# Software-pipeline reorder in the fused TTT + SwiGLU kernel: normalized-input transpose moved to the gate PSUM bank, final residual add moved one step later on the vector engine, and work reordered on the scalar, vector and tensor queues

A Trainium2 kernel in raw Bass, reviewed for correctness before it was run.

## The reference

~~~python
import numpy as np
import jax
import jax.numpy as jnp
def _softmax(x, axis=-1):
    return jax.nn.softmax(x, axis=axis)
def _gelu(x):
    return jax.nn.gelu(x, approximate=True)
def _silu(x):
    return jax.nn.silu(x)
def _sigmoid(x):
    return jax.nn.sigmoid(x)
def _layernorm(x, axis=-1, eps=1e-05):
    m = jnp.mean(x, axis=axis, keepdims=True)
    v = jnp.var(x, axis=axis, keepdims=True)
    return (x - m) / jnp.sqrt(v + eps)
def _scatter_add(tgt, idx, src, axis=0):
    return tgt.at[idx].add(src)
def _segment_sum(src, seg, n):
    return jax.ops.segment_sum(src, seg, n)
kernel_name = 'mk_sandwich_d1_jaxref_r8_a57384'
def setup_inputs(seed: int=0):
    np.random.seed(seed)
    _w = jnp.asarray
    def _L0_attn_setup():
        import jax, jax.numpy as jnp
        import numpy as np
        B, S, D = (8, 256, 128)
        key = jax.random.key(seed)
        k1, k2, k3, k4 = jax.random.split(key, 4)
        x = jax.random.normal(k1, (B, S, D), dtype=jnp.float32)
        W0 = jax.random.normal(k2, (D, D), dtype=jnp.float32) / jnp.sqrt(jnp.float32(D))
        Wkv = jax.random.normal(k3, (2 * D, D), dtype=jnp.float32) / jnp.sqrt(jnp.float32(D))
        bkv = jax.random.normal(k4, (2 * D,), dtype=jnp.float32) * 0.01
        eta = jnp.float32(0.1)
        return {'x': x, 'W0': W0, 'Wkv': Wkv, 'bkv': bkv, 'eta': eta}
    _L0_attn_in = _L0_attn_setup()
    def _L0_ffn_setup():
        import jax, jax.numpy as jnp
        import numpy as np
        DIM = 128
        HIDDEN = 384
        SCALE = 1.0 / 127.0
        def _dequant(w_int, dtype):
            return w_int.astype(dtype) * jnp.asarray(SCALE, dtype)
        key = jax.random.key(seed)
        k_x, k_g, k_u, k_d = jax.random.split(key, 4)
        x = jax.random.normal(k_x, (4, 256, DIM), dtype=jnp.float32)
        w_gate = jax.random.randint(k_g, (HIDDEN, DIM), -127, 128, dtype=jnp.int32)
        w_up = jax.random.randint(k_u, (HIDDEN, DIM), -127, 128, dtype=jnp.int32)
        w_down = jax.random.randint(k_d, (DIM, HIDDEN), -127, 128, dtype=jnp.int32)
        return {'x': x, 'w_gate': w_gate, 'w_up': w_up, 'w_down': w_down}
    _L0_ffn_in = _L0_ffn_setup()
    _d = {'L0_attn_x': _L0_attn_in['x'], 'L0_attn_W0': _L0_attn_in['W0'], 'L0_attn_Wkv': _L0_attn_in['Wkv'], 'L0_attn_bkv': _L0_attn_in['bkv'], 'L0_attn_eta': _L0_attn_in['eta'], 'L0_ffn_w_gate': _L0_ffn_in['w_gate'], 'L0_ffn_w_up': _L0_ffn_in['w_up'], 'L0_ffn_w_down': _L0_ffn_in['w_down']}
    _x0 = _d['L0_attn_x']
    _d['L0_attn_x'] = jax.random.normal(jax.random.fold_in(jax.random.key(seed), 1), (16, 256, 128), dtype=_x0.dtype)
    del _x0
    return _d
def reference(L0_attn_x, L0_attn_W0, L0_attn_Wkv, L0_attn_bkv, L0_attn_eta, L0_ffn_w_gate, L0_ffn_w_up, L0_ffn_w_down):
    def _L0_attn_ref(x, W0, Wkv, bkv, eta):
        import jax, jax.numpy as jnp
        import numpy as np
        B, S, D = (8, 256, 128)
        b, s, d = x.shape
        v = jnp.einsum('bsd,ed->bse', x, Wkv[d:, :]) + bkv[d:]
        scale = 2.0 / (b * d)
        def step(W, inp):
            xt, vt = inp
            y = xt @ W.T
            err = y - vt
            gW = scale * (err.T @ xt)
            return (W - eta * gW, y)
        xs = jnp.swapaxes(x, 0, 1)
        vs = jnp.swapaxes(v, 0, 1)
        _, ys = jax.lax.scan(step, W0, (xs, vs))
        return jnp.swapaxes(ys, 0, 1)
    def _L0_ffn_ref(x, w_gate, w_up, w_down):
        import jax, jax.numpy as jnp
        import numpy as np
        DIM = 128
        HIDDEN = 384
        SCALE = 1.0 / 127.0
        def _dequant(w_int, dtype):
            return w_int.astype(dtype) * jnp.asarray(SCALE, dtype)
        wg = _dequant(w_gate, x.dtype)
        wu = _dequant(w_up, x.dtype)
        wd = _dequant(w_down, x.dtype)
        gate = jnp.einsum('bsd,hd->bsh', x, wg)
        up = jnp.einsum('bsd,hd->bsh', x, wu)
        h = jax.nn.silu(gate) * up
        return jnp.einsum('bsh,dh->bsd', h, wd)
    x = L0_attn_x
    x = x + _layernorm(_L0_attn_ref(_layernorm(x, axis=-1), L0_attn_W0, L0_attn_Wkv, L0_attn_bkv, L0_attn_eta), axis=-1)
    x = x + _layernorm(_L0_ffn_ref(_layernorm(x, axis=-1), L0_ffn_w_gate, L0_ffn_w_up, L0_ffn_w_down), axis=-1)
    return x
_drawn_inputs = setup_inputs
def setup_inputs(seed=0):
    import zlib
    import numpy as np
    out = dict(_drawn_inputs(seed))
    spreads = {}
    factors = {'L0_attn_bkv': 64.0}
    for name, (base, spread) in spreads.items():
        noise = np.random.default_rng([zlib.crc32(name.encode()), seed]).standard_normal(out[name].shape)
        drawn = base * np.exp(spread * noise) if base else spread * noise
        out[name] = jnp.asarray(drawn.astype(out[name].dtype))
    for name, factor in factors.items():
        out[name] = (out[name] * factor).astype(out[name].dtype)
    return out
~~~

## The kernel before

This version passed the check below.

~~~python
from contextlib import ExitStack
import concourse.bass as bass
from concourse import mybir
F32 = mybir.dt.float32
F32R = mybir.dt.float32r
I32 = mybir.dt.int32
ALU = mybir.AluOpType
ACT = mybir.ActivationFunctionType
AX_X = mybir.AxisListType.X
def ttt_swiglu_kernel(nc, x, w0, wkv, bkv, eta, w_gate, w_up, w_down, out):
    BATCH, SEQ, D = x.shape
    HIDDEN = w_gate.shape[0]
    P = 128
    assert D == P and P % BATCH == 0 and HIDDEN % P == 0
    TS = P // BATCH
    CHUNKS = SEQ // TS
    GC = 2
    GROUPS = CHUNKS // GC
    HT = HIDDEN // P
    RING = 3
    assert TS == 8 and HT == 3 and CHUNKS % GC == 0
    EPS = 1e-5
    QSCALE = 1.0 / 127.0
    INV_SQRT_D = float(D) ** -0.5
    NSQ_COLS = P - 2 * BATCH
    MSQ_AT = 2 * BATCH
    HALF = P // 2
    LOADS = [(0, GC), (GC, 4 * GC), (4 * GC, CHUNKS)]
    with ExitStack() as ctx:
        def sb(name, shape, dt=F32):
            return ctx.enter_context(nc.sbuf_tensor(name, shape, dt))
        def psum(name, shape):
            return ctx.enter_context(nc.psum_tensor(name, shape, F32))
        def sem(name):
            return ctx.enter_context(nc.semaphore(name))
        X = sb("X", [P, CHUNKS, D])
        mean_var = sb("mean_var", [P, RING, GC, 2])
        neg_mean = sb("neg_mean", [P, CHUNKS])
        neg_mean_scaled = sb("neg_mean_scaled", [P, CHUNKS])
        rstd1 = sb("rstd1", [P, CHUNKS])
        shift1 = sb("shift1", [P, CHUNKS])
        raw_stats = sb("raw_stats", [P, RING, GC, 6])
        ident = sb("ident", [P, P])
        center = sb("center", [P, P])
        mask_m = sb("mask_m", [P, GC, P])
        mask_n = sb("mask_n", [P, GC, P])
        eps_col = sb("eps_col", [P, GC])
        neg_half = sb("neg_half", [P, GC])
        table_probe = sb("table_probe", [P, GC])
        eta_col = sb("eta_col", [P, 1])
        neg_c = sb("neg_c", [P, 1])
        w0_rows = sb("w0_rows", [P, D])
        wv_rows = sb("wv_rows", [P, D])
        bias = sb("bias", [P, D])
        bias_mean = sb("bias_mean", [P, 1])
        bias_hi = sb("bias_hi", [P, D], F32R)
        bias_lo = sb("bias_lo", [P, D], F32R)
        bias_parts = sb("bias_parts", [P, D], F32R)
        half_ones = sb("half_ones", [P, P], F32R)
        half_ones_f = sb("half_ones_f", [P, P])
        UT = sb("UT", [P, D])
        WvT = sb("WvT", [P, D])
        gate_i = sb("gate_i", [P, HT, D], I32)
        up_i = sb("up_i", [P, HT, D], I32)
        down_i = sb("down_i", [P, HIDDEN], I32)
        gate_f = sb("gate_f", [P, HT, D])
        up_f = sb("up_f", [P, HT, D])
        down_f = sb("down_f", [P, HIDDEN])
        gateT = sb("gateT", [P, HT, P], F32R)
        upT = sb("upT", [P, HT, P], F32R)
        downT = sb("downT", [P, HT, D])
        xn = [sb(f"xn{k}", [P, GC, D]) for k in range(RING)]
        XT = [sb(f"XT{k}", [P, GC, P]) for k in range(RING)]
        TT = [sb(f"TT{k}", [P, GC, P]) for k in range(RING)]
        M = sb("M", [P, GC, P])
        N = sb("N", [P, GC, P])
        Nsq = sb("Nsq", [P, GC, P])
        Qs = sb("Qs", [P, GC, HALF])
        R = sb("R", [P, D])
        E = sb("E", [P, D])
        y = [sb(f"y{k}", [P, GC, D]) for k in range(RING)]
        xn3 = sb("xn3", [P, GC, D])
        x3hi = sb("x3hi", [P, GC * P], F32R)
        x3lo = sb("x3lo", [P, GC * P], F32R)
        silu = [sb(f"silu{t}", [P, GC * P]) for t in range(HT)]
        h = [sb(f"h{t}", [P, GC, P]) for t in range(HT)]
        squares = {i: sb(f"squares{i}", [P, GC, D]) for i in (2, 3, 4)}
        var1 = [sb(f"var1_{k}", [P, GC]) for k in range(RING)]
        meansq = {i: [sb(f"meansq{i}_{k}", [P, GC]) for k in range(RING)] for i in (2, 3, 4)}
        meansq_eps = {i: [sb(f"meansq_eps{i}_{k}", [P, GC]) for k in range(RING)] for i in (2, 3, 4)}
        rstd = {i: [sb(f"rstd{i}_{k}", [P, GC]) for k in range(RING)] for i in (2, 3, 4)}
        ps_tgn = psum("ps_tgn", [P, 4, P])
        ps_pq = psum("ps_pq", [P, 4, P])
        ps_chain = psum("ps_chain", [P, 4, P])
        ps_y = [psum(f"ps_y{j}", [P, 4, P]) for j in range(GC)]
        ps_gate = psum("ps_gate", [P, 4, P])
        ps_up = psum("ps_up", [P, 4, P])
        ps_down = psum("ps_down", [P, 4, P])
        x_loaded = [sem(f"x_loaded{i}") for i in range(len(LOADS))]
        attn_params_loaded = sem("attn_params_loaded")
        ffn_params_loaded = sem("ffn_params_loaded")
        stored = sem("stored")
        consts = sem("consts")
        scaled = sem("scaled")
        setup_psum = sem("setup_psum")
        u_updated = sem("u_updated")
        wv_ready = sem("wv_ready")
        ffn_psum = sem("ffn_psum")
        ffn_float = sem("ffn_float")
        ffn_ready = sem("ffn_ready")
        raw_done, mean_done = sem("raw_done"), sem("mean_done")
        neg_mean_done = sem("neg_mean_done")
        var1_done, rstd1_done, shift1_done = sem("var1_done"), sem("rstd1_done"), sem("shift1_done")
        xn_done = sem("xn_done")
        xt_psum, xt_done = sem("xt_psum"), sem("xt_done")
        gram_psum, m_done, n_done = sem("gram_psum"), sem("m_done"), sem("n_done")
        nsq_psum, nsq_done = sem("nsq_psum"), sem("nsq_done")
        im_done = sem("im_done")
        p_psum, p_added = sem("p_psum"), sem("p_added")
        q_psum, q_done = sem("q_psum"), sem("q_done")
        qq_psum, t_done = sem("qq_psum"), sem("t_done")
        r_psum, r_done = sem("r_psum"), sem("r_done")
        e_psum, e_done = sem("e_psum"), sem("e_done")
        du_psum = sem("du_psum")
        y_psum, y_done = sem("y_psum"), sem("y_done")
        sq_done = {i: sem(f"sq{i}_done") for i in (2, 3, 4)}
        sq_eps_done = {i: sem(f"sq{i}_eps_done") for i in (2, 3, 4)}
        rstd_done = {i: sem(f"rstd{i}_done") for i in (2, 3, 4)}
        x2_done, xn3_done = sem("x2_done"), sem("xn3_done")
        xn3_psum, x3hi_done, x3lo_done = sem("xn3_psum"), sem("x3hi_done"), sem("x3lo_done")
        gate_psum, up_psum = sem("gate_psum"), sem("up_psum")
        silu_done, h_done = sem("silu_done"), sem("h_done")
        down_psum = sem("down_psum")
        out_done = sem("out_done")
        def has(b, off):
            return not isinstance(b, int) or 0 <= b + off < GROUPS
        def at(b, value):
            return isinstance(b, int) and b == value
        def reached(eng, semaphore, value):
            if not isinstance(value, int) or value > 0:
                eng.wait_ge(semaphore, value)
        def run_steps(eng, step, ahead, behind):
            first_full, last_full = behind, GROUPS - 1 - ahead
            rounds = (last_full - first_full + 1) // RING
            for b in range(-ahead, first_full):
                step(b, b % RING)
            with eng.Fori(0, rounds) as i:
                for s in range(RING):
                    step(i * RING + (first_full + s), (first_full + s) % RING)
            for b in range(first_full + RING * rounds, GROUPS + behind):
                step(b, b % RING)
        x_rows = x.rearrange("b (n t) d -> t b n d", t=TS)
        out_rows = out.rearrange("b (n t) d -> t b n d", t=TS)
        block = ctx.enter_context(nc.Block())
        @block.sync
        def _(sp):
            def load_x(i):
                first, end = LOADS[i]
                for t in range(TS):
                    sp.dma_start(X[BATCH * t:BATCH * (t + 1), first:end, :],
                                 x_rows[t, :, first:end, :]).then_inc(x_loaded[i], 16)
            load_x(0)
            sp.dma_start(eta_col[:], eta.partition_broadcast(P)).then_inc(attn_params_loaded, 16)
            sp.dma_start(w0_rows[:], w0).then_inc(attn_params_loaded, 16)
            sp.dma_start(wv_rows[:], wkv[D:2 * D, :]).then_inc(attn_params_loaded, 16)
            sp.dma_start(bias[:], bkv[0, D:2 * D].partition_broadcast(P)).then_inc(attn_params_loaded, 16)
            load_x(1)
            sp.dma_start(gate_i[:], w_gate.rearrange("(t p) d -> p t d", p=P)).then_inc(ffn_params_loaded, 16)
            sp.dma_start(up_i[:], w_up.rearrange("(t p) d -> p t d", p=P)).then_inc(ffn_params_loaded, 16)
            sp.dma_start(down_i[:], w_down).then_inc(ffn_params_loaded, 16)
            load_x(2)
            with sp.Fori(0, GROUPS) as g:
                sp.wait_ge(out_done, g * GC + GC)
                for t in range(TS):
                    sp.dma_start(out_rows[t, :, bass.ds(g * GC, GC), :],
                                 X[BATCH * t:BATCH * (t + 1), bass.ds(g * GC, GC), :]).then_inc(stored, 16)
            sp.wait_ge(stored, 16 * TS * GROUPS)
        @block.gpsimd
        def _(pool):
            g = nc.gpsimd
            g.memset(ident[:], 0.0).then_inc(consts, 1)
            g.memset(mask_m[:], 1.0).then_inc(consts, 1)
            g.memset(mask_n[:], 1.0).then_inc(consts, 1)
            g.memset(eps_col[:], EPS).then_inc(consts, 1)
            g.memset(neg_half[:], -0.5).then_inc(consts, 1)
            g.memset(Nsq[:, :, NSQ_COLS:P], 0.0).then_inc(consts, 1)
            g.memset(half_ones_f[:], 2.0 / P).then_inc(consts, 1)
            pool.wait_ge(consts, 7)
            g.affine_select(out=ident[:], in_=ident[:], compare_op=ALU.not_equal, fill=1.0, base=0,
                            pattern=[[-1, P]], channel_multiplier=1).then_inc(consts, 1)
            v = mask_m[:].rearrange("p c (j i) -> p c j i", i=BATCH)
            g.affine_select(out=v, in_=v, compare_op=ALU.is_gt, fill=0.0, base=0,
                            pattern=[[0, GC], [BATCH, TS], [0, BATCH]], channel_multiplier=-1).then_inc(consts, 1)
            v = mask_n[:].rearrange("p c (j i) -> p c j i", i=BATCH)
            g.affine_select(out=v, in_=v, compare_op=ALU.is_ge, fill=0.0, base=-BATCH,
                            pattern=[[0, GC], [-BATCH, TS], [0, BATCH]], channel_multiplier=1).then_inc(consts, 1)
            def inverse_root(i, c, k):
                pool.wait_ge(sq_done[i], c * GC + GC)
                g.tensor_tensor(meansq_eps[i][k][:], meansq[i][k][:], eps_col[:], ALU.add).then_inc(sq_eps_done[i], 1)
                pool.wait_ge(sq_eps_done[i], c + 1)
                g.tensor_tensor(rstd[i][k][:], meansq_eps[i][k][:], neg_half[:], ALU.pow).then_inc(rstd_done[i], 1)
            def step(b, k):
                k1, k2 = (k - 1) % RING, (k - 2) % RING
                if has(b, -1):
                    inverse_root(2, b - 1, k1)
                if has(b, 3):
                    a = b + 3
                    cols = bass.ds(a * GC, GC)
                    pool.wait_ge(mean_done, a * GC + GC)
                    g.tensor_tensor(var1[k][:], mean_var[:, k, :, 1], eps_col[:], ALU.add).then_inc(var1_done, 1)
                    pool.wait_ge(var1_done, a + 1)
                    g.tensor_tensor(rstd1[:, cols], var1[k][:], neg_half[:], ALU.pow).then_inc(rstd1_done, 1)
                    pool.wait_ge(rstd1_done, a + 1)
                    pool.wait_ge(neg_mean_done, 2 * a + 2)
                    g.tensor_tensor(shift1[:, cols], neg_mean[:, cols], rstd1[:, cols], ALU.mult).then_inc(shift1_done, 1)
                if has(b, -1):
                    inverse_root(3, b - 1, k1)
                if has(b, 2):
                    a = b + 2
                    ident_both = ident[:].unsqueeze(1).to_broadcast([P, GC, P])
                    pool.wait_ge(m_done, a + 1)
                    g.tensor_tensor(TT[k1][:, :, :], M[:], ident_both, ALU.add).then_inc(im_done, 1)
                if has(b, -2):
                    inverse_root(4, b - 2, k2)
            run_steps(pool, step, 3, 2)
        @block.scalar
        def _(act):
            s = nc.scalar
            def square_sum(i, c, j, k, src, shift=0.0):
                s.activation(squares[i][:, j, :], src, ACT.Square, bias=shift, scale=INV_SQRT_D,
                             accum_out=meansq[i][k][:, j:j + 1]).then_inc(sq_done[i], 1)
            def silu_tile(c, t):
                act.wait_ge(gate_psum, c * HT + (t + 1))
                s.activation(silu[t][:], ps_gate[:, 0:GC, :].rearrange("p c r -> p (c r)"), ACT.Silu,
                             scale=QSCALE).then_inc(silu_done, 1)
            def evict_e(b, j):
                act.wait_ge(e_psum, b * GC + (j + 1))
                s.activation(E[:], ps_y[j][:, 0, :], ACT.Identity).then_inc(e_done, 1)
            def evict_y(b, j, k):
                act.wait_ge(y_psum, b * GC + (j + 1))
                s.activation(y[k][:, j, :], ps_y[j][:, 0, :], ACT.Identity).then_inc(y_done, 1)
            def square_y(b, j, k):
                act.wait_ge(y_done, b * GC + (j + 1))
                square_sum(2, b, j, k, y[k][:, j, :])
            def ffn_weights():
                act.wait_ge(ffn_psum, 1)
                s.activation(gateT[:], ps_gate[:, 0:HT, :], ACT.Identity).then_inc(ffn_ready, 1)
                act.wait_ge(ffn_psum, 2)
                s.activation(upT[:], ps_up[:, 0:HT, :], ACT.Identity).then_inc(ffn_ready, 1)
                act.wait_ge(ffn_psum, 3)
                s.activation(downT[:], ps_down[:, 0:HT, :], ACT.Identity).then_inc(ffn_ready, 1)
            def step(b, k):
                k1, k2 = (k - 1) % RING, (k - 2) % RING
                if has(b, 2):
                    a = b + 2
                    act.wait_ge(shift1_done, a + 1)
                    reached(act, du_psum, b * GC)
                    for j in range(GC):
                        n = a * GC + j
                        s.activation(xn[k1][:, j, :], X[:, n, :], ACT.Identity, bias=shift1[:, bass.ds(n, 1)],
                                     scale=rstd1[:, bass.ds(n, 1)]).then_inc(xn_done, 1)
                if has(b, -2):
                    silu_tile(b - 2, 0)
                if has(b, 0):
                    evict_e(b, 0)
                if has(b, -2):
                    silu_tile(b - 2, 1)
                if has(b, 2):
                    act.wait_ge(xt_psum, b + 3)
                    s.activation(XT[k1][:], ps_tgn[:, 0:GC, :], ACT.Identity).then_inc(xt_done, 1)
                if has(b, 0):
                    evict_y(b, 0, k)
                if has(b, -1):
                    for j in range(GC):
                        n = (b - 1) * GC + j
                        act.wait_ge(x2_done, n + 1)
                        square_sum(3, b - 1, j, k1, X[:, n, :], neg_mean_scaled[:, bass.ds(n, 1)])
                if has(b, -2):
                    silu_tile(b - 2, 2)
                if has(b, 1):
                    act.wait_ge(q_psum, b + 2)
                    s.activation(Qs[:], ps_pq[:, 0:GC, 0:HALF], ACT.Identity).then_inc(q_done, 1)
                if has(b, 0):
                    evict_e(b, 1)
                    square_y(b, 0, k)
                if has(b, -2):
                    act.wait_ge(down_psum, b - 1)
                    for j in range(GC):
                        square_sum(4, b - 2, j, k2, ps_down[:, j, :])
                if has(b, 0):
                    evict_y(b, 1, k)
                    square_y(b, 1, k)
                if has(b, 2):
                    act.wait_ge(nsq_psum, b + 3)
                    if at(b, -2):
                        act.wait_ge(consts, 7)
                    s.activation(Nsq[:, :, 0:NSQ_COLS], ps_tgn[:, 0:GC, 0:NSQ_COLS],
                                 ACT.Identity).then_inc(nsq_done, 1)
                if has(b, -1):
                    act.wait_ge(xn3_psum, b)
                    s.activation(x3hi[:], ps_pq[:, 0:GC, :].rearrange("p c r -> p (c r)"),
                                 ACT.Identity).then_inc(x3hi_done, 1)
                if at(b, -1):
                    ffn_weights()
            act.wait_ge(consts, 7)
            s.activation(table_probe[:], eps_col[:], ACT.Silu)
            run_steps(act, step, 2, 2)
        @block.vector
        def _(dve):
            v = nc.vector
            def setup():
                dve.wait_ge(attn_params_loaded, 4 * 16)
                v.tensor_tensor(w0_rows[:], w0_rows[:], wv_rows[:], ALU.subtract).then_inc(scaled, 1)
                v.tensor_reduce(bias_mean[:], bias[:], AX_X, ALU.add).then_inc(scaled, 1)
                v.tensor_scalar(neg_c[:], eta_col[:], -2.0 / (BATCH * D), None, ALU.mult).then_inc(scaled, 1)
                dve.wait_ge(consts, 10)
                v.tensor_scalar(center[:], ident[:], 1.0 / D, None, ALU.subtract).then_inc(scaled, 1)
                dve.wait_ge(scaled, 3)
                v.tensor_scalar(mask_m[:], mask_m[:], neg_c[:, 0:1], None, ALU.mult).then_inc(scaled, 1)
                v.tensor_scalar(mask_n[:], mask_n[:], neg_c[:, 0:1], None, ALU.mult).then_inc(scaled, 1)
                v.tensor_scalar(bias_mean[:], bias_mean[:], 1.0 / D, None, ALU.mult).then_inc(scaled, 1)
                dve.wait_ge(scaled, 7)
                v.tensor_scalar(bias[:], bias[:], bias_mean[:, 0:1], None, ALU.subtract).then_inc(scaled, 1)
                v.tensor_copy(half_ones[:], half_ones_f[:]).then_inc(scaled, 1)
                dve.wait_ge(scaled, 8)
                v.tensor_copy(bias_hi[:], bias[:]).then_inc(scaled, 1)
                dve.wait_ge(scaled, 10)
                v.tensor_tensor(bias_lo[:], bias[:], bias_hi[:].bitcast(F32), ALU.subtract).then_inc(scaled, 1)
                v.tensor_copy(bias_parts[0:HALF, :], bias_hi[0:HALF, :].bitcast(F32)).then_inc(scaled, 1)
                dve.wait_ge(scaled, 11)
                v.tensor_copy(bias_parts[HALF:P, :], bias_lo[HALF:P, :].bitcast(F32)).then_inc(scaled, 1)
                dve.wait_ge(setup_psum, 1)
                v.tensor_copy(UT[:], ps_y[0][:, 0, :]).then_inc(u_updated, 1)
                dve.wait_ge(setup_psum, 2)
                v.tensor_copy(WvT[:], ps_y[1][:, 0, :]).then_inc(wv_ready, 1)
            def ffn_weights():
                dve.wait_ge(ffn_params_loaded, 3 * 16)
                v.tensor_copy(gate_f[:], gate_i[:]).then_inc(ffn_float, 1)
                v.tensor_copy(up_f[:], up_i[:]).then_inc(ffn_float, 1)
                v.tensor_copy(down_f[:], down_i[:]).then_inc(ffn_float, 1)
            def evict_r(b, j):
                dve.wait_ge(r_psum, b * GC + (j + 1))
                v.tensor_tensor(R[:], ps_chain[:, 0, :], bias[:], ALU.subtract).then_inc(r_done, 1)
            def update_u(b, j):
                dve.wait_ge(du_psum, b * GC + (j + 1))
                v.scalar_tensor_tensor(out=UT[:], in0=ps_chain[:, 1, :], scalar=neg_c[:, 0:1], in1=UT[:],
                                       op0=ALU.mult, op1=ALU.add).then_inc(u_updated, 1)
            def h_tile(c, t):
                dve.wait_ge(up_psum, c * HT + (t + 1))
                dve.wait_ge(silu_done, c * HT + (t + 1))
                v.scalar_tensor_tensor(out=h[t][:], in0=ps_up[:, 0:GC, :], scalar=QSCALE * QSCALE,
                                       in1=silu[t][:].rearrange("p (c r) -> p c r", c=GC),
                                       op0=ALU.mult, op1=ALU.mult).then_inc(h_done, 1)
            def step(b, k):
                k1, k2 = (k - 1) % RING, (k - 2) % RING
                if has(b, 3):
                    a = b + 3
                    for i, (first, _) in enumerate(LOADS):
                        if at(a * GC, first):
                            dve.wait_ge(x_loaded[i], 16 * TS)
                    for j in range(GC):
                        v.bn_stats(raw_stats[:, k, j, :], X[:, a * GC + j, :]).then_inc(raw_done, 1)
                    dve.wait_ge(raw_done, a * GC + GC)
                if has(b, 0):
                    evict_r(b, 0)
                if has(b, 3):
                    a = b + 3
                    for j in range(GC):
                        v.bn_aggr(mean_var[:, k, j, :], raw_stats[:, k, j, :]).then_inc(mean_done, 1)
                if has(b, 1):
                    a = b + 1
                    dve.wait_ge(im_done, a + 1)
                    dve.wait_ge(p_psum, a + 1)
                    t_cols = TT[(k + 1) % RING][:, :, MSQ_AT:P]
                    v.tensor_tensor(t_cols, ps_pq[:, 0:GC, MSQ_AT:P], t_cols, ALU.add).then_inc(p_added, 1)
                if has(b, 3):
                    a = b + 3
                    cols = bass.ds(a * GC, GC)
                    dve.wait_ge(mean_done, a * GC + GC)
                    v.tensor_scalar(neg_mean[:, cols], mean_var[:, k, :, 0], -1.0, None,
                                    ALU.mult).then_inc(neg_mean_done, 1)
                    v.tensor_scalar(neg_mean_scaled[:, cols], mean_var[:, k, :, 0], -INV_SQRT_D, None,
                                    ALU.mult).then_inc(neg_mean_done, 1)
                if at(b, -3):
                    setup()
                if has(b, -2):
                    h_tile(b - 2, 0)
                if has(b, -1):
                    c = b - 1
                    dve.wait_ge(rstd_done[2], b)
                    dve.wait_ge(y_done, b * GC)
                    for j in range(GC):
                        n = c * GC + j
                        v.scalar_tensor_tensor(out=X[:, n, :], in0=y[k1][:, j, :], scalar=rstd[2][k1][:, j:j + 1],
                                               in1=X[:, n, :], op0=ALU.mult, op1=ALU.add).then_inc(x2_done, 1)
                if has(b, 0):
                    update_u(b, 0)
                if has(b, -2):
                    h_tile(b - 2, 1)
                    h_tile(b - 2, 2)
                if has(b, 0):
                    evict_r(b, 1)
                if has(b, -1):
                    c = b - 1
                    dve.wait_ge(rstd_done[3], b)
                    dve.wait_ge(x2_done, b * GC)
                    for j in range(GC):
                        n = c * GC + j
                        v.tensor_scalar(xn3[:, j, :], X[:, n, :], neg_mean[:, bass.ds(n, 1)],
                                        rstd[3][k1][:, j:j + 1], ALU.add, ALU.mult).then_inc(xn3_done, 1)
                if has(b, 2):
                    dve.wait_ge(gram_psum, b + 3)
                    v.tensor_tensor(M[:], ps_tgn[:, 0:GC, :], mask_m[:], ALU.mult).then_inc(m_done, 1)
                    v.tensor_tensor(N[:], ps_tgn[:, 0:GC, :], mask_n[:], ALU.mult).then_inc(n_done, 1)
                if has(b, 1):
                    a = b + 1
                    dve.wait_ge(qq_psum, a + 1)
                    dve.wait_ge(p_added, a + 1)
                    quarter = TT[(k + 1) % RING][0:HALF, :, HALF:P]
                    v.tensor_tensor(quarter, ps_pq[0:HALF, 0:GC, HALF:P], quarter, ALU.add).then_inc(t_done, 1)
                if has(b, 0):
                    update_u(b, 1)
                if at(b, -2):
                    ffn_weights()
                if has(b, -1):
                    dve.wait_ge(xn3_psum, b)
                    dve.wait_ge(x3hi_done, b)
                    v.tensor_tensor(x3lo[:], ps_pq[:, 0:GC, :].rearrange("p c r -> p (c r)"),
                                    x3hi[:].bitcast(F32), ALU.subtract).then_inc(x3lo_done, 1)
                if has(b, -2):
                    c = b - 2
                    dve.wait_ge(rstd_done[4], c + 1)
                    for j in range(GC):
                        n = c * GC + j
                        v.scalar_tensor_tensor(out=X[:, n, :], in0=ps_down[:, j, :], scalar=rstd[4][k2][:, j:j + 1],
                                               in1=X[:, n, :], op0=ALU.mult, op1=ALU.add).then_inc(out_done, 1)
            run_steps(dve, step, 3, 2)
        @block.tensor
        def _(pe):
            mm = nc.tensor.matmul
            def setup():
                pe.wait_ge(scaled, 4)
                mm(ps_y[0][:, 0, :], w0_rows[:], center[:], start=True, stop=True).then_inc(setup_psum, 1)
                mm(ps_y[1][:, 0, :], wv_rows[:], center[:], start=True, stop=True).then_inc(setup_psum, 1)
            def ffn_weights():
                for i, (src, dst) in enumerate(((gate_f, ps_gate), (up_f, ps_up))):
                    pe.wait_ge(ffn_float, i + 1)
                    for t in range(HT):
                        last = nc.tensor.transpose(dst[:, t, :], src[:, t, :], ident[:])
                    last.then_inc(ffn_psum, 1)
                pe.wait_ge(ffn_float, 3)
                for t in range(HT):
                    last = mm(ps_down[:, t, :], down_f[:, t * P:(t + 1) * P], center[:], start=True, stop=True)
                last.then_inc(ffn_psum, 1)
            def chain_r(b, j, k):
                n = b * GC + j
                pe.wait_ge(u_updated, n + 1)
                pe.wait_ge(xt_done, b + 1)
                mm(ps_chain[:, 0, :], XT[k][:, j, :], UT[:], start=True, stop=True).then_inc(r_psum, 1)
            def chain_e(b, j, k):
                n = b * GC + j
                pe.wait_ge(r_done, n + 1)
                pe.wait_ge(t_done, b + 1)
                if at(n, 0):
                    pe.wait_ge(wv_ready, 1)
                reached(pe, y_done, n - 1)
                mm(ps_y[j][:, 0, :], TT[k][:, j, :], R[:], start=True, stop=False,
                   skip_group_check=True).then_inc(e_psum, 1)
            def chain_u(b, j, k):
                n = b * GC + j
                pe.wait_ge(e_done, n + 1)
                mm(ps_chain[:, 1, :], xn[k][:, j, :], E[:], start=True, stop=True).then_inc(du_psum, 1)
                mm(ps_y[j][:, 0, :], XT[k][:, j, :], WvT[:], start=False, stop=False, skip_group_check=True)
                if at(n, 0):
                    pe.wait_ge(scaled, 13)
                mm(ps_y[j][:, 0, :], half_ones[:], bias_parts[:], start=False, stop=True,
                   skip_group_check=True).then_inc(y_psum, 1)
            def gate_up(c, t):
                if t == 0:
                    pe.wait_ge(x3hi_done, c + 1)
                    pe.wait_ge(x3lo_done, c + 1)
                    if at(c, 0):
                        pe.wait_ge(ffn_ready, 3)
                reached(pe, silu_done, c * HT + t)
                flat = ps_gate[:, 0:GC, :].rearrange("p c r -> p (c r)")
                mm(flat, gateT[:, t, :], x3hi[:], start=True, stop=False)
                mm(flat, gateT[:, t, :], x3lo[:], start=False, stop=True).then_inc(gate_psum, 1)
                reached(pe, h_done, c * HT + t)
                flat = ps_up[:, 0:GC, :].rearrange("p c r -> p (c r)")
                mm(flat, upT[:, t, :], x3hi[:], start=True, stop=False)
                mm(flat, upT[:, t, :], x3lo[:], start=False, stop=True).then_inc(up_psum, 1)
            def down(c, j):
                if j == 0:
                    reached(pe, out_done, c * GC)
                for t in range(HT):
                    pe.wait_ge(h_done, c * HT + (t + 1))
                    last = mm(ps_down[:, j, :], h[t][:, j, :], downT[:, t, :], start=(t == 0), stop=(t == HT - 1))
                if j == GC - 1:
                    last.then_inc(down_psum, 1)
            def step(b, k):
                k1, kn = (k - 1) % RING, (k + 1) % RING
                if has(b, 0):
                    chain_r(b, 0, k)
                if has(b, -2):
                    gate_up(b - 2, 0)
                if has(b, 1):
                    pe.wait_ge(nsq_done, b + 2)
                    pe.wait_ge(im_done, b + 2)
                    reached(pe, t_done, b + 1)
                    reached(pe, x3lo_done, b - 1)
                    for j in range(GC):
                        last = mm(ps_pq[:, j, MSQ_AT:P], Nsq[:, j, :], TT[kn][:, j, MSQ_AT:P], start=True, stop=True)
                    last.then_inc(p_psum, 1)
                if has(b, 0):
                    chain_e(b, 0, k)
                if has(b, -2):
                    gate_up(b - 2, 1)
                if has(b, 2):
                    a = b + 2
                    pe.wait_ge(xn_done, a * GC + GC)
                    reached(pe, nsq_done, b + 2)
                    if at(b, -2):
                        pe.wait_ge(consts, 10)
                    for j in range(GC):
                        last = nc.tensor.transpose(ps_tgn[:, j, :], xn[k1][:, j, :], ident[:])
                    last.then_inc(xt_psum, 1)
                if has(b, 0):
                    chain_u(b, 0, k)
                if has(b, -2):
                    gate_up(b - 2, 2)
                if has(b, 1):
                    pe.wait_ge(p_added, b + 2)
                    for j in range(GC):
                        last = mm(ps_pq[:, j, 0:HALF], Nsq[:, j, :], TT[kn][:, j, HALF:P], start=True, stop=True)
                    last.then_inc(q_psum, 1)
                if has(b, 0):
                    chain_r(b, 1, k)
                if has(b, -2):
                    down(b - 2, 0)
                if has(b, 2):
                    pe.wait_ge(xt_done, b + 3)
                    for j in range(GC):
                        last = mm(ps_tgn[:, j, :], XT[k1][:, j, :], XT[k1][:, j, :], start=True, stop=True)
                    last.then_inc(gram_psum, 1)
                if has(b, 0):
                    chain_e(b, 1, k)
                if has(b, -2):
                    down(b - 2, 1)
                if has(b, 1):
                    pe.wait_ge(q_done, b + 2)
                    for j in range(GC):
                        last = mm(ps_pq[0:HALF, j, HALF:P], Nsq[:, j, 0:HALF], Qs[:, j, :], start=True, stop=True)
                    last.then_inc(qq_psum, 1)
                if has(b, 0):
                    chain_u(b, 1, k)
                if has(b, 2):
                    pe.wait_ge(m_done, b + 3)
                    pe.wait_ge(n_done, b + 3)
                    for j in range(GC):
                        last = mm(ps_tgn[:, j, 0:NSQ_COLS], M[:, j, :], N[:, j, 0:NSQ_COLS], start=True, stop=True)
                    last.then_inc(nsq_psum, 1)
                if has(b, -1):
                    pe.wait_ge(xn3_done, b * GC)
                    if has(b, 1):
                        pe.wait_ge(t_done, b + 2)
                    for j in range(GC):
                        last = nc.tensor.transpose(ps_pq[:, j, :], xn3[:, j, :], ident[:])
                    last.then_inc(xn3_psum, 1)
                if at(b, -2):
                    ffn_weights()
            setup()
            run_steps(pe, step, 2, 2)
_NAMES = ["L0_attn_x", "L0_attn_W0", "L0_attn_Wkv", "L0_attn_bkv", "L0_attn_eta",
          "L0_ffn_w_gate", "L0_ffn_w_up", "L0_ffn_w_down"]
def kernel(**inputs):
    import numpy as np
    import concourse.bacc as bacc
    from concourse.bass_utils import run_bass_kernel_spmd
    nc = bacc.Bacc("TRN2", target_bir_lowering=False, num_devices=1)
    arrays, args = {}, []
    for name in _NAMES:
        a = np.ascontiguousarray(inputs[name])
        if a.ndim < 2:
            a = a.reshape(1, -1)
        arrays[name + "_dram"] = a
        args.append(nc.dram_tensor(name + "_dram", a.shape, mybir.dt.from_np(a.dtype), kind="ExternalInput").ap())
    shape = inputs["L0_attn_x"].shape
    out = nc.dram_tensor("out_dram", shape, F32, kind="ExternalOutput").ap()
    ttt_swiglu_kernel(nc, *args, out)
    result = run_bass_kernel_spmd(nc, [arrays], core_ids=[0])
    return result.results[0]["out_dram"]
~~~

## The change

The change takes the second-norm transpose out of `ps_pq`, which the inverse-building chain needs, and puts it in `ps_gate`, which is idle between the last silu of one group and the first gate matmul of the next. This drops the wait that tied the P products to `x3lo` and the one that tied the transpose to `t_done`. The final residual add moves from the end of step c+2 to the start of step c+3 on the vector engine, so that it no longer stalls that queue, and the vector pipeline becomes three steps deep behind. The recurrence-critical `evict_r` comes first in each vector step, and the transpose and its `x3hi` eviction come earlier on the tensor and scalar queues.

~~~diff
--- before.py
+++ after.py
@@ -281,26 +281,26 @@
                     act.wait_ge(q_psum, b + 2)
                     s.activation(Qs[:], ps_pq[:, 0:GC, 0:HALF], ACT.Identity).then_inc(q_done, 1)
                 if has(b, 0):
                     evict_e(b, 1)
+                if has(b, 0):
                     square_y(b, 0, k)
                 if has(b, -2):
                     act.wait_ge(down_psum, b - 1)
                     for j in range(GC):
                         square_sum(4, b - 2, j, k2, ps_down[:, j, :])
+                if has(b, -1):
+                    act.wait_ge(xn3_psum, b)
+                    s.activation(x3hi[:], ps_gate[:, 0:GC, :].rearrange("p c r -> p (c r)"),
+                                 ACT.Identity).then_inc(x3hi_done, 1)
                 if has(b, 0):
                     evict_y(b, 1, k)
+                if has(b, 0):
                     square_y(b, 1, k)
                 if has(b, 2):
                     act.wait_ge(nsq_psum, b + 3)
-                    if at(b, -2):
-                        act.wait_ge(consts, 7)
                     s.activation(Nsq[:, :, 0:NSQ_COLS], ps_tgn[:, 0:GC, 0:NSQ_COLS],
                                  ACT.Identity).then_inc(nsq_done, 1)
-                if has(b, -1):
-                    act.wait_ge(xn3_psum, b)
-                    s.activation(x3hi[:], ps_pq[:, 0:GC, :].rearrange("p c r -> p (c r)"),
-                                 ACT.Identity).then_inc(x3hi_done, 1)
                 if at(b, -1):
                     ffn_weights()
             act.wait_ge(consts, 7)
             s.activation(table_probe[:], eps_col[:], ACT.Silu)
@@ -352,28 +352,47 @@
                                        in1=silu[t][:].rearrange("p (c r) -> p c r", c=GC),
                                        op0=ALU.mult, op1=ALU.mult).then_inc(h_done, 1)
             def step(b, k):
                 k1, k2 = (k - 1) % RING, (k - 2) % RING
+                if has(b, 0):
+                    evict_r(b, 0)
+                if has(b, -3):
+                    c = b - 3
+                    dve.wait_ge(rstd_done[4], c + 1)
+                    for j in range(GC):
+                        n = c * GC + j
+                        v.scalar_tensor_tensor(out=X[:, n, :], in0=ps_down[:, j, :], scalar=rstd[4][k][:, j:j + 1],
+                                               in1=X[:, n, :], op0=ALU.mult, op1=ALU.add).then_inc(out_done, 1)
                 if has(b, 3):
                     a = b + 3
                     for i, (first, _) in enumerate(LOADS):
                         if at(a * GC, first):
                             dve.wait_ge(x_loaded[i], 16 * TS)
                     for j in range(GC):
                         v.bn_stats(raw_stats[:, k, j, :], X[:, a * GC + j, :]).then_inc(raw_done, 1)
-                    dve.wait_ge(raw_done, a * GC + GC)
-                if has(b, 0):
-                    evict_r(b, 0)
-                if has(b, 3):
-                    a = b + 3
-                    for j in range(GC):
-                        v.bn_aggr(mean_var[:, k, j, :], raw_stats[:, k, j, :]).then_inc(mean_done, 1)
+                if has(b, -2):
+                    h_tile(b - 2, 0)
                 if has(b, 1):
                     a = b + 1
                     dve.wait_ge(im_done, a + 1)
                     dve.wait_ge(p_psum, a + 1)
+                    if has(b, 3):
+                        dve.wait_ge(raw_done, (b + 3) * GC + GC)
                     t_cols = TT[(k + 1) % RING][:, :, MSQ_AT:P]
                     v.tensor_tensor(t_cols, ps_pq[:, 0:GC, MSQ_AT:P], t_cols, ALU.add).then_inc(p_added, 1)
+                if has(b, 3):
+                    if not has(b, 1):
+                        dve.wait_ge(raw_done, (b + 3) * GC + GC)
+                    for j in range(GC):
+                        v.bn_aggr(mean_var[:, k, j, :], raw_stats[:, k, j, :]).then_inc(mean_done, 1)
+                if has(b, -1):
+                    c = b - 1
+                    dve.wait_ge(rstd_done[2], b)
+                    dve.wait_ge(y_done, b * GC)
+                    for j in range(GC):
+                        n = c * GC + j
+                        v.scalar_tensor_tensor(out=X[:, n, :], in0=y[k1][:, j, :], scalar=rstd[2][k1][:, j:j + 1],
+                                               in1=X[:, n, :], op0=ALU.mult, op1=ALU.add).then_inc(x2_done, 1)
                 if has(b, 3):
                     a = b + 3
                     cols = bass.ds(a * GC, GC)
                     dve.wait_ge(mean_done, a * GC + GC)
@@ -382,22 +401,13 @@
                     v.tensor_scalar(neg_mean_scaled[:, cols], mean_var[:, k, :, 0], -INV_SQRT_D, None,
                                     ALU.mult).then_inc(neg_mean_done, 1)
                 if at(b, -3):
                     setup()
-                if has(b, -2):
-                    h_tile(b - 2, 0)
-                if has(b, -1):
-                    c = b - 1
-                    dve.wait_ge(rstd_done[2], b)
-                    dve.wait_ge(y_done, b * GC)
-                    for j in range(GC):
-                        n = c * GC + j
-                        v.scalar_tensor_tensor(out=X[:, n, :], in0=y[k1][:, j, :], scalar=rstd[2][k1][:, j:j + 1],
-                                               in1=X[:, n, :], op0=ALU.mult, op1=ALU.add).then_inc(x2_done, 1)
                 if has(b, 0):
                     update_u(b, 0)
                 if has(b, -2):
                     h_tile(b - 2, 1)
+                if has(b, -2):
                     h_tile(b - 2, 2)
                 if has(b, 0):
                     evict_r(b, 1)
                 if has(b, -1):
@@ -419,23 +429,16 @@
                     quarter = TT[(k + 1) % RING][0:HALF, :, HALF:P]
                     v.tensor_tensor(quarter, ps_pq[0:HALF, 0:GC, HALF:P], quarter, ALU.add).then_inc(t_done, 1)
                 if has(b, 0):
                     update_u(b, 1)
+                if has(b, -1):
+                    dve.wait_ge(xn3_psum, b)
+                    dve.wait_ge(x3hi_done, b)
+                    v.tensor_tensor(x3lo[:], ps_gate[:, 0:GC, :].rearrange("p c r -> p (c r)"),
+                                    x3hi[:].bitcast(F32), ALU.subtract).then_inc(x3lo_done, 1)
                 if at(b, -2):
                     ffn_weights()
-                if has(b, -1):
-                    dve.wait_ge(xn3_psum, b)
-                    dve.wait_ge(x3hi_done, b)
-                    v.tensor_tensor(x3lo[:], ps_pq[:, 0:GC, :].rearrange("p c r -> p (c r)"),
-                                    x3hi[:].bitcast(F32), ALU.subtract).then_inc(x3lo_done, 1)
-                if has(b, -2):
-                    c = b - 2
-                    dve.wait_ge(rstd_done[4], c + 1)
-                    for j in range(GC):
-                        n = c * GC + j
-                        v.scalar_tensor_tensor(out=X[:, n, :], in0=ps_down[:, j, :], scalar=rstd[4][k2][:, j:j + 1],
-                                               in1=X[:, n, :], op0=ALU.mult, op1=ALU.add).then_inc(out_done, 1)
-            run_steps(dve, step, 3, 2)
+            run_steps(dve, step, 3, 3)
         @block.tensor
         def _(pe):
             mm = nc.tensor.matmul
             def setup():
@@ -506,9 +509,8 @@
                 if has(b, 1):
                     pe.wait_ge(nsq_done, b + 2)
                     pe.wait_ge(im_done, b + 2)
                     reached(pe, t_done, b + 1)
-                    reached(pe, x3lo_done, b - 1)
                     for j in range(GC):
                         last = mm(ps_pq[:, j, MSQ_AT:P], Nsq[:, j, :], TT[kn][:, j, MSQ_AT:P], start=True, stop=True)
                     last.then_inc(p_psum, 1)
                 if has(b, 0):
@@ -550,23 +552,24 @@
                     pe.wait_ge(q_done, b + 2)
                     for j in range(GC):
                         last = mm(ps_pq[0:HALF, j, HALF:P], Nsq[:, j, 0:HALF], Qs[:, j, :], start=True, stop=True)
                     last.then_inc(qq_psum, 1)
+                if has(b, -1):
+                    pe.wait_ge(xn3_done, b * GC)
+                    reached(pe, silu_done, (b - 1) * HT)
+                    if at(b, 1):
+                        pe.wait_ge(ffn_ready, 1)
+                    for j in range(GC):
+                        last = nc.tensor.transpose(ps_gate[:, j, :], xn3[:, j, :], ident[:])
+                    last.then_inc(xn3_psum, 1)
                 if has(b, 0):
                     chain_u(b, 1, k)
                 if has(b, 2):
                     pe.wait_ge(m_done, b + 3)
                     pe.wait_ge(n_done, b + 3)
                     for j in range(GC):
                         last = mm(ps_tgn[:, j, 0:NSQ_COLS], M[:, j, :], N[:, j, 0:NSQ_COLS], start=True, stop=True)
                     last.then_inc(nsq_psum, 1)
-                if has(b, -1):
-                    pe.wait_ge(xn3_done, b * GC)
-                    if has(b, 1):
-                        pe.wait_ge(t_done, b + 2)
-                    for j in range(GC):
-                        last = nc.tensor.transpose(ps_pq[:, j, :], xn3[:, j, :], ident[:])
-                    last.then_inc(xn3_psum, 1)
                 if at(b, -2):
                     ffn_weights()
             setup()
             run_steps(pe, step, 2, 2)
~~~

## The check

The check is the build for the chip, then a run in the instruction-level simulator with its race detector on. The run must end, and the outputs must be finite and agree with the reference within bounds. The ways it can end:

A. it passes
B. a data race: two accesses to the same memory (SBUF, PSUM or DRAM) that nothing orders, a PSUM bank conflict among them
C. a semaphore race: a wait that different increments can meet, or an increment or clear that is not ordered with a wait and can change what the wait sees
D. deadlock or hang: instructions wait on each other for ever, whether the build finds the cycle, the simulator stops, or the run times out
E. NaN or inf turns up in an output or on the way
F. wrong values: finite, but they differ from the reference by more than the check allows
G. a read of memory that was never written or still holds another tile's data, or an access out of bounds
H. the build refuses the kernel: no space, an operand or instruction that the hardware rules do not allow, or a check of the builder such as low-precision accumulation
I. the chip stops the program with an error

## The review, before the run

Constants: GROUPS=16, GC=2, HT=3, RING=3. Step b handles group b.

**`ps_gate`, the riskiest place, now with three uses.**
- The transpose of group b-1 overwrites what the silus of group b-2 read. It waits `reached(pe, silu_done, (b - 1) * HT)`, which is all three silus of group b-2.
- At b=1 that value is 0 and no wait is emitted. The remaining hazard is the scalar read for `gateT`, covered by `if at(b, 1): pe.wait_ge(ffn_ready, 1)`. b=1 is an integer in the tensor prologue (-2..1), so the wait exists.
- Scalar reads after `xn3_psum`. Vector reads after `x3hi_done`, so the two do not share the bank at once.
- The next gate matmul waits `x3hi_done` and `x3lo_done` at c+1.
- `pe.wait_ge(ffn_ready, 3)` under `at(c, 0)` is never emitted, because b=2 is the first loop trip and c is symbolic. This was so before. `x3hi_done` ≥ 1 covers it, since the scalar queue writes all three weights at step -1 and `x3hi` at step 1.

**`ps_pq` after the removed waits.** P(b+1) waits `t_done` ≥ b+1, the last vector read of the previous group. Q waits `p_added` and QQ waits `q_done`. Every column read is written by P, Q or QQ of the same group, so nothing depended on the old transpose filling the bank.

**`x3hi`, `x3lo`, `xn3` (single buffers).** Both x3 writes wait `xn3_psum` ≥ b. The tensor queue issues that transpose after `gate_up(b-2, 2)`, so the old halves have been read. `xn3` is rewritten only after the vector queue waited `xn3_psum` in the previous step.

**Late output add.**
- At step b, c=b-3, and `rstd[4][k]` uses b%3 = c%3. Pool wrote slot `k2` = (c+2-2)%3, the same slot.
- `down(c,0)` at step c+2 waits `out_done` ≥ 2c. That is out(c-1), issued at vector step c+2 just after `evict_r(b, 0)`.
- Pool reuses the slot for group c+3 only after `sq_done[4]`, hence after `down_psum`, hence after `out_done` ≥ 2(c+3).
- `run_steps(dve, step, 3, 3)`: prologue -3..2, loop 3..11, epilogue 12..18. Step 18 emits out(15) and `out_done` reaches 32, which is what the store loop needs.
- The load waits fall at b=-3, -2 and 1, all integers in the prologue.

**Moved `raw_done` wait.** For b=-3 and -2 the `if not has(b, 1)` branch emits it. For -1..12, loop included, it sits before `p_added`. Every `bn_aggr` is covered.

**`mean_var` ring.** `bn_aggr(b+3)` overwrites group b's slot. `evict_r(b,0)` precedes it and depends on XT(b), so on `shift1` of group b, so on pool's read.

**`h` and `silu`.** `h_tile(b-2,0)` follows out(b-3), which implies down(b-3) is done; `up_psum` implies the same. Each silu write follows `gate_psum`, and the tensor queue has already waited for the older h tile.

**Deadlock.** Within step b:
- P4 `chain_e` needs V1 `evict_r`.
- `gate_up(b-2,1)` needs h tile 0, which now precedes `p_added`; its `up_psum` comes from `gate_up(b-2,0)`, issued before P(b+1).
- `x2` needs pool's rstd2 from step b-1's squares.
- sq3 needs `x2`, rstd3 needs sq3, and `xn3` needs rstd3. The transpose needs `xn3` and silu 2; silu 2 follows sq3.
- `x3hi` needs the transpose. `evict_y(b,1)` needs `chain_u(b,1)`, whose `e_done` comes before `x3hi` on the scalar queue.
- `x3lo` comes last. No cycle exists, and steps 16–18 drain likewise.

**Removed `consts` wait.** `act.wait_ge(consts, 7)` before `table_probe` already covers it, and the tensor queue waits `consts` ≥ 10 before reading `Nsq`.

**Numerics and shapes.** Same operations, same values, same fp32 transpose shape.

Least trusted: the `ps_gate` handover at b=1 and b=2. Numbers and order close it.

A 0.91, B 0.03, C 0.01, D 0.02, E 0.005, F 0.01, G 0.005, H 0.01, I 0.00

Forecast: A.

## The result

The version passed the check.

## Which parts matter

Each of these was run through the same check:

- the change without its part at lines 295 to 356 (from `if at(b, -2):`) of the kernel before: deadlocked ("DeadlockException: Deadlock detected! / simulate(): machine quiescent with 25 timeline(s) still parked — deadlock: /   core 0 I-1058: parked on SemWait { wait: SyncWait { sync_type: semaphore, id: 139, ant_name: Some("du_psum"), wait_mode: sem_ge_imm, wait_value: Some(1), wait_reg: None }, receive_overhead_ns: 7 }")
- the change without its part at lines 363 to 376 (from `dve.wait_ge(raw_done, a * GC + GC)`) of the kernel before: failed with a data race ("RaceCondition: Single-core race (core 0) / WRITE(R) without proper synchronization with prior op READ(R) which is PE instruction #33, but this WRITE is only synchronized with PE instructions through #30. / Prior Instruction I-1715 :  PE Matmult wait:S[wv_ready]>=1 out=[dt.float32@ps_y0_set:[[512, 128], [1, 128]]] in=[dt.float32@R_set:[[128, 128], [1, 128]], dt.float32@TT0_set:[[256, 128], [1, 128]]] start_tensor_calc=True stop_tensor_calc=False tile_size=(128, 128) tile_position=(0, 0)  update:S[e_psum]++1")
- the change without its part at lines 510 to 568 (from `reached(pe, x3lo_done, b - 1)`) of the kernel before: produced NaN or inf ("NonfiniteError: dt.float32@ps_down_set:[[512, 128], [1, 128]]_acted has 16379 nonfinite elements, 99.969482421875%")

## Why

The run ended with no race reported and the outputs agreed with the reference. The three part runs show that the moves come in matched pieces. None of them isolates a single wait.

**`evict_r(b, 0)` must appear once per vector step.** Two runs bracket this.
- **No copy.** Without lines 295 to 356, the insertion at the top is gone while the old place stays removed, so no `evict_r(b, 0)` is emitted.
  - Tensor queue order at step 0: `chain_r(0, 0)`, the P products, `chain_e(0, 0)`, then `chain_u(0, 0)`.
  - Vector queue order: `update_u(0, 0)`, and later `evict_r(0, 1)`, the only producer of `r_done` left.
  - `chain_e(0, 0)` waits for `r_done` ≥ 1. `update_u(0, 0)` waits for `du_psum` ≥ 1, which comes from `chain_u(0, 0)`, behind the blocked `chain_e`.
  - The tool's parked wait on `du_psum` with value 1 is this one: `b * GC + (j + 1)` is 1 only at b=0, j=0.
- **Two copies.** Without lines 363 to 376, the old `evict_r(b, 0)` returns beside the new one.
  - Counting tensor products and transposes from 1: setup 2, step -2 has 6 plus 9 for the weights, and step -1 has 12. `chain_r(0, 0)` is then 30, the two P products are 31 and 32, and `chain_e(0, 0)` is 33.
  - The second copy waits only for `r_psum` ≥ 1, which is 30, and writes `R` while 33 may still read it. These are the message's #30 and #33, and `wv_ready` marks the first `chain_e`.

**`ps_gate` must be named by writer and readers alike.** Without lines 510 to 568 the tensor queue transposes `xn3` into `ps_pq`, while `x3hi` and `x3lo` read `ps_gate`. All semaphores still balance, and the first fault reported was non-finite values in the activation of `ps_down`.
- By reading, `x3hi` first takes the transposed gate weights and afterwards the previous group's last gate sums. They are multiplied by integer weights again for each group, so they grow until the square overflows. The message does not name the group.

**Ordering inside `ps_gate`.** The overwrite comes after the silu reads through `reached(pe, silu_done, (b - 1) * HT)`.
- By reading, an earlier line orders it too. `down(b - 2, 0)` waits for the third `h_done`, and that h tile waited for the third `silu_done`.
- `pe.wait_ge(ffn_ready, 1)` at b=1 is likewise implied. `xn3` of group 0 needs squares that the scalar queue issues after `ffn_weights()`.
- Dropping either wait is not run. By reading, moving the transpose with its `silu_done` wait ahead of `gate_up(b - 2, 2)` would hang, because the third silu of group b-2 needs that gate product; this is also not run.

**Removed `ps_pq` waits.** P, Q and QQ write every column that is read, and `reached(pe, t_done, b + 1)` keeps the next P behind the last read.

**Late residual add.** `rstd[4][k]` is right because (b-3)%3 equals b%3. Keeping `k2` would name group b-2's slot (not run).
- `run_steps(dve, step, 3, 3)` reaches step 18, which emits group 15, so `out_done` reaches 32. With `behind` left at 2 the loop would start at b=2, where `has` is true for a symbolic b, so its first trip would index group -1; and the last step would be 17, so group 15 would never be added (by reading, not run).
- `down(c, 0)` still waits for `out_done`, so `ps_down` is not overwritten early.

**Moved `raw_done` wait.** It runs before `bn_aggr` on both branches: in the P block where `has(b, 1)` holds, otherwise under `if not has(b, 1):`.

The evidence does not settle which waits are necessary, or whether the reorder saves time.

## On a chip

The PSUM page of the Trainium skill says the chip does not arbitrate two engines on one bank and quadrant, so on silicon the `ps_gate` handover rests on the semaphores in the code and the order within each queue. No time on a chip and no chip precision for the float32r products is shown.

## The review in hindsight

The forecast was right. The deciding steps were the ring and range arithmetic: "`rstd[4][k]` uses b%3 = c%3", and "Step 18 emits out(15) and `out_done` reaches 32". The other was the walk through step b for a cycle, which followed the `xn3` transpose and `x3hi` in their new places. It also closed the split `raw_done` wait for the loop trips, where `has` is always true.

It named the `ps_gate` handover as the riskiest place and matched writer and readers on that bank. The run with the tensor part left out shows that a mismatch there does fail.

One small gap: it rests the silu-to-transpose order on `silu_done` and the b=1 order on `ffn_ready`. It does not note that `down(b - 2, 0)` and the `xn3` dependence already give the same orders. Seeing that would have lowered the risk of its least trusted place.

It used `evict_r(b, 0)` in its new place but did not say outright that exactly one copy remains. The part runs show that zero copies deadlock and two copies race.

## What to carry to other kernels

When a change moves an instruction on a queue, count its copies per trip: here none gave a deadlock and two gave a race. When a handoff moves to another PSUM bank, check that the writer and every reader name the same bank, because balanced semaphores do not show it: the run with a mismatch failed on values, not on ordering. When a stage moves one step later, recompute its ring slot and the depth of the prologue and the epilogue.
